# A change to a kernel

A Trainium2 kernel in raw Bass. Each change is traced through the code before it is run; then its result is given, and at the end why.

## The kernel

This version passes the check below. Parts that the changes do not touch are left out, as marked.

~~~python
from contextlib import ExitStack
import concourse.bass as bass
from concourse import mybir
F32 = mybir.dt.float32
BF16 = mybir.dt.bfloat16
ALU = mybir.AluOpType
ACT = mybir.ActivationFunctionType
X = mybir.AxisListType.X
P = 128
D = 128
BATCH = 2
T = 1024
NT = T // P
TILES = BATCH * NT
# ... lines 15 to 18 left out
A_HD = 4
A_V = 8
GROUPS = 8
TERM_Q = (0, 0, 1, 0, 1, 2)
TERM_K = (0, 1, 0, 2, 1, 0)
M_ROW = len(TERM_Q) * A_HD
H = 16
C = 64
HID = H * C
QKV = 4 * HID
# ... lines 29 to 32 left out
FT = 4
class Count:
    def __init__(self, sem, per, first=0):
        self.sem, self.per, self.first, self.n = sem, per, first, 0
    def at(self, it, k):
        return it * self.per + (self.first + k)
    def next(self, it):
        self.n += 1
# ... lines 41 to 53 stand in the diff
        ps_t = ctx.enter_context(nc.psum_tensor("a1_ps_t", [P, 2, FT * P], F32))
        ps_qk = ctx.enter_context(nc.psum_tensor("a1_ps_qk", [P, 2, 2, FT * P], F32))
        ps_v = ctx.enter_context(nc.psum_tensor("a1_ps_v", [P, FT * P], F32))
        ps_n = ctx.enter_context(nc.psum_tensor("a1_ps_n", [PROJ, E], F32))
        x_loaded = sem("x_loaded")
        first_loaded = sem("first_loaded")
        loaded = sem("loaded")
        filled = sem("filled")
# ... lines 62 to 67 left out
        qkv_taken = sem("qkv_taken", 3 * S)
# ... lines 69 to 75 left out
        piece = lambda s: slice(s * FT, (s + 1) * FT)
        cols = lambda s: slice(s * FT * P, (s + 1) * FT * P)
        first = ("ident", "w_attn")
        rest = [name for name in loads if name not in first]
        @block.sync
        def _(sp):
            sp.dma_start(x_all[:], a["x"]).then_inc(x_loaded.sem, 16)
            for name in rest[0::2]:
                sp.dma_start(k[name][:], a[name]).then_inc(loaded.sem, 16)
            sp.wait_ge(loaded.sem, 16 * len(rest))
        def parts(eng_ns, eng, step, rows, i, s):
            left = qk[:, i, cols(s)]
            for part in range(3):
                dst = rows[:, part, cols(s)]
                eng_ns.tensor_copy(dst, left).then_inc(step.sem, 1)
                eng.wait_ge(step.sem, step.next(0))
                if part < 2:
                    eng_ns.tensor_tensor(left, left, dst, ALU.subtract).then_inc(step.sem, 1)
                    eng.wait_ge(step.sem, step.next(0))
# ... lines 95 to 100 stand in the diff
            for s in range(S):
                nc.vector.tensor_tensor(xn[:, piece(s)], xn[:, piece(s)],
                                        st[:, 3, piece(s)].unsqueeze(2).broadcast_to([P, FT, D]), ALU.mult).then_inc(xn_ready.sem, 1)
            dve.wait_ge(loaded.sem, 16 * len(rest))
            lams = k["lams"]
            nc.vector.tensor_tensor(k["tmp"][:, 0:2, :], lams[:, 0:4:2, :], lams[:, 1:4:2, :], ALU.mult).then_inc(const_step.sem, 1)
            dve.wait_ge(const_step.sem, const_step.next(0))
            nc.vector.tensor_reduce(lams[:, 2, 0:2], k["tmp"][:, 0:2, :], X, ALU.add).then_inc(const_step.sem, 1)
            dve.wait_ge(const_step.sem, const_step.next(0))
            nc.vector.tensor_scalar(t32[:, 4, 0:1], k["temp"][:], CLAMP_MAX, None, ALU.min).then_inc(const_step.sem, 1)
            dve.wait_ge(const_step.sem, const_step.next(0))
            nc.vector.tensor_tensor(t32[:, 0, :], k["sim"][:], k["sim"][:], ALU.mult).then_inc(const_step.sem, 1)
            dve.wait_ge(const_step.sem, const_step.next(0))
            for s in range(S):
                dve.wait_ge(qkv_taken.sem, 3 * s + 1)
                parts(nc.vector, dve, q_step, rows_q, 0, s)
            dve.wait_ge(norm_psum.sem, 1)
            nc.vector.tensor_copy(t32[:, 1, :], ps_n[:]).then_inc(const_step.sem, 1)
            dve.wait_ge(const_step.sem, const_step.next(0))
            dve.wait_ge(norm_ready.sem, 1)
            nc.vector.tensor_scalar(t32[:, 3, :], t32[:, 2, :], 1e-12, None, ALU.max).then_inc(const_step.sem, 1)
            dve.wait_ge(const_step.sem, const_step.next(0))
            nc.vector.reciprocal(t32[:, 5, :], t32[:, 3, :]).then_inc(const_step.sem, 1)
            dve.wait_ge(const_step.sem, const_step.next(0))
            nc.vector.tensor_tensor(t32[:, 0, :], k["sim"][:], t32[:, 5, :], ALU.mult).then_inc(const_step.sem, 1)
            dve.wait_ge(const_step.sem, const_step.next(0))
            dve.wait_ge(exps_done.sem, 2)
            nc.vector.tensor_scalar(k["simn"][:], t32[:, 0, :], t32[:, 4, 1:2], None, ALU.mult).then_inc(const_step.sem, 1)
            dve.wait_ge(const_step.sem, const_step.next(0))
            nc.vector.tensor_tensor(k["tmp"][:, 3, 0:1], lams[:, 0, 0:1], lams[:, 0, 1:2], ALU.subtract).then_inc(const_step.sem, 1)
            dve.wait_ge(const_step.sem, const_step.next(0))
            nc.vector.tensor_scalar(k["lam"][:], k["tmp"][:, 3, 0:1], LAMBDA_INIT, None, ALU.add).then_inc(const_step.sem, 1)
            dve.wait_ge(const_step.sem, const_step.next(0))
            nc.vector.tensor_scalar(k["gamma8"][:], k["gamma"][:], 1.0 - LAMBDA_INIT, None, ALU.mult).then_inc(const_step.sem, 1)
            dve.wait_ge(const_step.sem, const_step.next(0))
            const_step.check()
        @block.gpsimd
        def _(pool):
# ... lines 139 to 144 stand in the diff
            for s in range(S):
                pool.wait_ge(qkv_taken.sem, 3 * s + 2)
                parts(nc.gpsimd, pool, k_step, rows_k, 1, s)
            pool.wait_ge(const_step.sem, 5)
            nc.gpsimd.tensor_tensor(t32[:, 2, :], t32[:, 1, :], k["ph"][0:PROJ, 0:E], ALU.pow).then_inc(norm_ready.sem, 1)
        @block.scalar
        def _(act):
            for name in first:
                act.dma_start(k[name][:], a[name]).then_inc(first_loaded.sem, 16)
            for name in rest[1::2]:
                act.dma_start(k[name][:], a[name]).then_inc(loaded.sem, 16)
            def copy_xnT(s):
# ... lines 157 to 162 stand in the diff
                act.wait_ge(qkv_psum.sem, 3 * s + 1)
                nc.scalar.activation(qk[:, 0, cols(s)], ps_qk[:, s % 2, 0], ACT.Copy, scale=1.0 / A_HD).then_inc(qkv_taken.sem, 1)
# ... lines 165 to 171 stand in the diff
        @block.tensor
        def _(pe):
            def turn(s):
                pe.wait_ge(xn_ready.sem, s + 1)
                if s >= 2:
                    pe.wait_ge(xnT_ready.sem, s - 1)
                for n in range(FT):
                    last = nc.tensor.transpose(ps_t[:, s % 2, n * P:(n + 1) * P], xn[:, s * FT + n, :], k["ident"][:])
                last.then_inc(xnT_psum.sem, 1)
            pe.wait_ge(first_loaded.sem, 16 * len(first))
            turn(0)
            for s in range(S):
# ... lines 184 to 186 left out
                for i in range(2):
                    if s >= 2:
                        pe.wait_ge(qkv_taken.sem, 3 * (s - 2) + i + 1)
                    nc.tensor.matmul(ps_qk[:, s % 2, i], k["w_attn"][:, i * D:(i + 1) * D], xnT[:, cols(s)],
                                     start=True, stop=True).then_inc(qkv_psum.sem, 1)
                if s >= 1:
                    pe.wait_ge(qkv_taken.sem, 3 * s)
# ... lines 194 to 197 left out
            pe.wait_ge(filled.sem, 3)
            pe.wait_ge(const_step.sem, 4)
            nc.tensor.matmul(ps_n[:], k["ones32"][:], t32[:, 0, :], start=True, stop=True).then_inc(norm_psum.sem, 1)
def layernorm_statistics(nc, dve, step, x, xn, sq, st, it):
    n = xn.shape[1]
    step.n = 0
    nc.vector.tensor_reduce(st[:, 0, :], x, X, ALU.add).then_inc(step.sem, 1)
    dve.wait_ge(step.sem, step.next(it))
    nc.vector.scalar_tensor_tensor(xn[:], st[:, 0, :].unsqueeze(2).broadcast_to([P, n, D]), -1.0 / D, x,
                                   ALU.mult, ALU.add).then_inc(step.sem, 1)
    dve.wait_ge(step.sem, step.next(it))
    nc.vector.tensor_tensor(sq[:], xn[:], xn[:], ALU.mult).then_inc(step.sem, 1)
    dve.wait_ge(step.sem, step.next(it))
# ... lines 211 to 273 stand in the diff
                pool.wait_ge(bias_step.sem, bias_step.next(0))
                if part < 2:
# ... lines 276 to 459 stand in the diff
    with ExitStack() as ctx:
        sb = lambda n, s, d=F32: ctx.enter_context(nc.sbuf_tensor("a3_" + n, s, d))
        sem = lambda n, per: Count(ctx.enter_context(nc.semaphore("a3_" + n)), per)
        sq = sb("sq", [P, TILES * HV, A_V])
        ms = sb("ms", [P, 4, TILES * HV])
        nrm = sb("nrm", [P, TILES * HV, A_V])
        nT = sb("nT", [P, TILES * P])
        ps_t = ctx.enter_context(nc.psum_tensor("a3_ps_t", [P, TILES * P], F32))
        ps_o = ctx.enter_context(nc.psum_tensor("a3_ps_o", [P, TILES, D], F32))
        stat_step = sem("stat_step", 4)
        root_ready = sem("root_ready", 1)
        scaled = sem("scaled", 2 * S)
# ... lines 472 to 476 left out
        piece = lambda s: slice(s * FT, (s + 1) * FT)
        heads = lambda s: slice(s * FT * HV, (s + 1) * FT * HV)
        cols = lambda s: slice(s * FT * P, (s + 1) * FT * P)
        @block.vector
        def _(dve):
            a = att[:].rearrange("p n (h c) -> p (n h) c", c=A_V)
            nc.vector.tensor_tensor(sq[:], a, a, ALU.mult).then_inc(stat_step.sem, 1)
            dve.wait_ge(stat_step.sem, 1)
            nc.vector.tensor_reduce(ms[:, 0, :], sq[:], X, ALU.add).then_inc(stat_step.sem, 1)
            dve.wait_ge(stat_step.sem, 2)
            nc.vector.tensor_scalar(ms[:, 1, :], ms[:, 0, :], 1.0 / A_V, EPS, ALU.mult, ALU.add).then_inc(stat_step.sem, 1)
            dve.wait_ge(root_ready.sem, 1)
            nc.vector.reciprocal(ms[:, 3, :], ms[:, 2, :]).then_inc(stat_step.sem, 1)
            dve.wait_ge(stat_step.sem, 4)
            for s in range(S):
                nc.vector.tensor_tensor(nrm[:, heads(s)], a[:, heads(s)],
                                        ms[:, 3, heads(s)].unsqueeze(2).broadcast_to([P, FT * HV, A_V]), ALU.mult).then_inc(scaled.sem, 1)
                dve.wait_ge(scaled.sem, 2 * s + 1)
                nc.vector.tensor_tensor(nrm[:, heads(s)], nrm[:, heads(s)],
                                        gamma8[:].unsqueeze(1).broadcast_to([P, FT * HV, A_V]), ALU.mult).then_inc(scaled.sem, 1)
            for s in range(S):
                dve.wait_ge(o_psum.sem, s + 1)
                nc.vector.tensor_tensor(x_all[:, piece(s)], ps_o[:, piece(s)], x_all[:, piece(s)], ALU.add).then_inc(added.sem, 1)
            dve.wait_ge(added.sem, S)
        @block.scalar
        def _(act):
            act.wait_ge(stat_step.sem, 3)
            nc.scalar.activation(ms[:, 2, :], ms[:, 1, :], ACT.Sqrt).then_inc(root_ready.sem, 1)
            for s in range(S):
                act.wait_ge(nT_psum.sem, s + 1)
                nc.scalar.copy(nT[:, cols(s)], ps_t[:, cols(s)]).then_inc(nT_ready.sem, 1)
        @block.tensor
        def _(pe):
            for s in range(S):
                pe.wait_ge(scaled.sem, 2 * s + 2)
# ... lines 512 to 520 left out
def phase_f(nc, tag, x_all, k, out_dram):
    S = TILES // FT
    with ExitStack() as ctx:
        sb = lambda n, s, d=F32: ctx.enter_context(nc.sbuf_tensor(f"{tag}_{n}", s, d))
        sem = lambda n, per: Count(ctx.enter_context(nc.semaphore(f"{tag}_{n}")), per)
        xn = sb("xn", [P, TILES, D])
        sq = sb("sq", [P, TILES, D])
# ... lines 528 to 552 left out
        exp_done = sem("exp_done", 1)
# ... lines 554 to 560 left out
        piece = lambda s: slice(s * FT, (s + 1) * FT)
# ... lines 562 to 640 left out
                    last = nc.tensor.transpose(ps_a[:, tile(n)], xn[:, n, :], k["ident"][:])
# ... lines 642 to 658 left out
                    last = nc.tensor.transpose(ps_a[0:E * R_PAD, tile(n)], down[:, n].rearrange("p e r -> p (e r)"), k["ident"][:])
# ... lines 660 to 672 left out
def phase_b(nc, x_all, k):
    ROWS = 4
    FIRST = C // 2
    CH = ([(0, j, FIRST) for j in range(0, FIRST, ROWS)] + [(0, j, C - j) for j in range(FIRST, C, ROWS)]
          + [(1, j, FIRST - j) for j in range(0, FIRST, ROWS)])
    N = len(CH)
# ... lines 679 to 681 left out
    IB = P // H
    Q_BANK, T_BANK, V_BANK, ACC_BANK = 0, 1, 2, 4
# ... lines 684 to 688 left out
    with ExitStack() as ctx:
        sb = lambda n, s, d=F32: ctx.enter_context(nc.sbuf_tensor("b_" + n, s, d))
        sem = lambda n, per: Count(ctx.enter_context(nc.semaphore("b_" + n)), per)
# ... lines 692 to 703 left out
        sq = p_ring[:, 1].rearrange("p (n d) -> p n d", n=TILES)
        ps = ctx.enter_context(nc.psum_tensor("b_ps", [P, 8, 512], F32))
# ... lines 706 to 721 left out
        exp_done = sem("exp_done", N)
# ... lines 723 to 735 left out
        def chunk(ring, c):
            half, j0, n = CH[c]
# ... lines 738 to 745 left out
        def values(c):
            j0 = CH[c][1]
            bank, j = V_BANK + j0 // FIRST, j0 % FIRST
            return ps[:, bank, j * H:(j + ROWS) * H].rearrange("p (j h) -> p j h", h=H)
        @block.vector
        def _(dve):
            def multiply(it, buf, c, first):
                half, j0, n = CH[c]
# ... lines 754 to 767 left out
            def maxima(it, half, last=False):
                q = ps[:, Q_BANK].rearrange("p (i h) -> p i h", h=H)
                t = ps[:, T_BANK].rearrange("p (i h) -> p i h", h=H)
                back = slice(C - 1, C - 1 - FIRST, -1) if half == 0 else slice(FIRST - 1, None, -1)
                at = lambda r: r[:].rearrange("p (h c) -> p c h", h=H)[:, back, :]
                dve.wait_ge(q_psum.sem, q_psum.at(it, half + 1))
                dve.wait_ge(scan_done.sem, scan_done.at(it, 4))
                if half == 1 and not last:
                    dve.wait_ge(key_taken.sem, key_taken.at(it + 1, 2))
                nc.vector.tensor_tensor(m[:, half], q, at(kmax), ALU.mult).then_inc(m_step.sem, 1)
                nc.vector.tensor_tensor(t, q, at(kmin), ALU.mult).then_inc(m_step.sem, 1)
                dve.wait_ge(m_step.sem, m_step.at(it, 3 * half + 2))
                nc.vector.tensor_tensor(m[:, half], t, m[:, half], ALU.max).then_inc(m_step.sem, 1)
# ... lines 781 to 816 left out
            for s in range(TILES // FT):
                piece = slice(s * FT, (s + 1) * FT)
# ... lines 819 to 834 left out
        def _(pool):
            def shift(it, c):
                half = CH[c][0]
# ... lines 838 to 875 left out
        def _(pe):
# ... lines 877 to 896 left out
            def vals(it, buf, part):
                linear(V_BANK + part, buf, 2, part).then_inc(v_psum.sem, 1)
            def add_up(ring, bank, c):
                half, j0, n = CH[c]
                rows = chunk(ring, c)
                for r in reversed(range(ROWS)) if n == ROWS else range(ROWS):
                    j = j0 + r
                    valid = min(FIRST, C - FIRST * half - j)
                    for b in range(0, valid, IB):
                        hi = min(valid, b + IB)
                        width = (hi - b) * H
# ... lines 908 to 918 left out
            def tile(it, buf, first, last):
                for c in range(N):
                    half = CH[c][0]
                    if c in BEGIN and not first:
                        pe.wait_ge(finish_step.sem, finish_step.at(it - 1, 2 * half + 2))
                    pe.wait_ge(exp_done.sem, exp_done.at(it, c + 1))
                    add_up(p_ring, ACC_BANK + 2 * half + 1, c).then_inc(p_summed.sem, 1)
# ... lines 926 to 946 left out
                    add_up(ev_ring, ACC_BANK + 2 * half, c).then_inc(ev_summed.sem, 1)
# ... lines 948 to 950 left out
                    last = nc.tensor.transpose(ps[:, ACC_BANK + s, n * P:(n + 1) * P], xn[:, s * FT + n, :], k["ident"][:])
# ... lines 952 to 963 left out
def build(nc, a, out):
    with ExitStack() as ctx, ExitStack() as ctx_a:
        sb = lambda n, s, d=F32: ctx.enter_context(nc.sbuf_tensor(n, s, d))
        sb_a = lambda n, s, d=F32: ctx_a.enter_context(nc.sbuf_tensor(n, s, d))
        x_all = sb("x_all", [P, TILES, D])
        k = {}
        for name, shape, dt in (
            ("ident", [P, P], F32), ("wT", [P, D], F32), ("wpT", [P, PROJ], F32), ("wdT", [P, E * R_PAD], F32),
            ("wu", [E * R_PAD, D], F32), ("bp", [PROJ, 1], F32), ("sim", [PROJ, E], F32), ("temp", [PROJ, 1], F32),
            ("rank4", [P, E], F32), ("wqkv", [P, 4, HID], F32), ("bo", [P, D], F32), ("wo", [P, HID // P, D], F32),
            ("reset_max", [P, HID // 2], BF16), ("reset_min", [P, HID // 2], BF16),
        ):
            k[name] = sb("k_" + name, shape, dt)
        loads = list(k)
        for name, shape in (("pw", [P, 64]), ("ph", [P, 64]), ("ones32", [PROJ, PROJ]), ("simn", [PROJ, E]), ("lam", [P, 1]),
                            ("gamma8", [P, A_V]), ("tmp", [P, 4, A_HD])):
            k[name] = sb("k_" + name, shape)
        k["ones3"] = sb("ones3", [3, P], BF16)
        k["bias3"] = sb("bias3", [3, 4, HID], BF16)
# ... lines 983 to 999 stand in the diff
        phase_b(nc, x_all, k)
        phase_f(nc, "f2", x_all, k, out)
def kernel(**inputs):
    import ml_dtypes
    import numpy as np
    import concourse.bacc as bacc
    from concourse.bass_utils import run_bass_kernel_spmd as run
    i = {n: np.asarray(v) for n, v in inputs.items()}
    A, B, F = "L0_attn_a_", "L0_attn_b_", "L0_ffn_"
    bf = ml_dtypes.bfloat16
    rows = lambda v, n=P: np.ascontiguousarray(np.broadcast_to(v, (n,) + v.shape))
    x = i[A + "x"]
    column = np.arange(HID).reshape(H, C)
    by_query = column[:, ::-1].T.reshape(HID)
    by_key = column.T.reshape(HID)
    arrays = {
        "x": x, "w_attn": i[A + "w_attn"], "w_proj": i[A + "w_proj"],
        "lams": rows(np.stack([i[A + "lambda_q1"], i[A + "lambda_k1"], i[A + "lambda_q2"], i[A + "lambda_k2"]])),
        "gamma": rows(i[A + "gamma"]),
# ... lines 1019 to 1025 stand in the diff
    wd = np.zeros((E, R_PAD, D), np.float32)
    wu = np.zeros((E, R_PAD, D), np.float32)
    for e in range(E):
        d, u = i[F + f"Wd{e}"], i[F + f"Wu{e}"]
        wd[e, :d.shape[0]] = d
        wu[e, :u.shape[1]] = u.T
    arrays["wdT"] = wd.reshape(E * R_PAD, D).T
    arrays["wu"] = wu.reshape(E * R_PAD, D)
    arrays["ident"] = np.eye(P, dtype=np.float32)
    arrays["ident_b"] = np.eye(P, dtype=np.float32).astype(bf)
# ... lines 1036 to 1052 stand in the diff
    arrays["reset_min"] = rows(np.where(first, BIG, -BIG).astype(bf))
    nc = bacc.Bacc("TRN2", target_bir_lowering=False, num_devices=1)
    feeds, args = {}, {}
    for name, v in arrays.items():
        v = np.ascontiguousarray(v)
        feeds[f"in_{name}"] = v
        args[name] = nc.dram_tensor(f"in_{name}", v.shape, mybir.dt.from_np(v.dtype), kind="ExternalInput").ap()
    args["x"] = args["x"].rearrange("b (n p) d -> p (b n) d", p=P)
    out = nc.dram_tensor("out", x.shape, F32, kind="ExternalOutput").ap()
# ... lines 1062 to 1064 left out
~~~

## The check

Each version is built for the chip and then run in the instruction-level simulator with its race detector on. The run must end, and the outputs must be finite and agree with the reference within bounds. A version can fail by a data race, a semaphore race, a deadlock, NaN or inf, wrong values, a read of memory that it has not written, or a refusal by the build. The simulator fills memory that was never written with NaN and refuses most reads of bytes that still belong to an earlier tile. The race detector takes semaphore waits and drains, with what follows from them, as order. Queue order serves between TensorE's matmuls and transposes, except in the row-tile case below; on another engine it does not order a compute instruction's write after an earlier compute instruction's read, whatever the distance. It also counts as data races, when nothing orders them, two engines on one PSUM bank and 32-partition quadrant, reads included; two matmuls from different row tiles of one tiling mode into one bank and quadrant; and two Pool instructions in which different Q7 cores both read or both write the same 16 partitions, the cores being counted from each operand's start partition. A wait on an engine's compute instruction covers its earlier compute instructions. Most reads of SBUF or PSUM bytes last written under another tensor's name are refused, padding included.

## Change 1, to the kernel above

~~~diff
--- before.py
+++ after.py
@@ -41,13 +41,12 @@
         return self.at(it, self.n)
     def check(self):
         assert self.n == self.per, (self.sem, self.n, self.per)
-def phase_a1(nc, a, loads, x_all, k, t32, rows_q, rows_k, v_nat):
+def phase_a1(nc, a, loads, x_all, k, t32, rows_q, rows_k, rq, rk, v1, sq):
     S = TILES // FT
     with ExitStack() as ctx:
         sb = lambda n, s, d=F32: ctx.enter_context(nc.sbuf_tensor("a1_" + n, s, d))
         sem = lambda n, per=0: Count(ctx.enter_context(nc.semaphore("a1_" + n)), per)
         xn = sb("xn", [P, TILES, D])
-        sq = sb("sq", [P, TILES, D])
         st = sb("st", [P, 4, TILES])
         xnT = sb("xnT", [P, TILES * P])
         qk = sb("qk", [P, 2, TILES * P])
@@ -95,6 +94,7 @@
         @block.vector
         def _(dve):
             nc.vector.memset(k["ones3"][:], 1.0)
+            nc.vector.memset(rq[:], 0.0)
             dve.wait_ge(x_loaded.sem, 16)
             layernorm_statistics(nc, dve, stat_step, x_all[:], xn, sq, st, 0)
             dve.wait_ge(rstd_ready.sem, 1)
@@ -139,6 +139,10 @@
             nc.gpsimd.memset(k["pw"][:], -0.5).then_inc(filled.sem, 1)
             nc.gpsimd.memset(k["ph"][:], 0.5).then_inc(filled.sem, 1)
             nc.gpsimd.memset(k["ones32"][:], 1.0).then_inc(filled.sem, 1)
+            nc.gpsimd.memset(v1[:], 0.0).then_inc(filled.sem, 1)
+            pool.wait_ge(filled.sem, 4)
+            nc.gpsimd.memset(v1[:, :, :, A_V:A_V + 1], 1.0).then_inc(filled.sem, 1)
+            nc.gpsimd.memset(rk[:], 1.0).then_inc(filled.sem, 1)
             pool.wait_ge(filled.sem, 3)
             pool.wait_ge(stat_step.sem, 5)
             nc.gpsimd.tensor_tensor(st[:, 3, :], st[:, 2, :], k["pw"][:, 0:TILES], ALU.pow).then_inc(rstd_ready.sem, 1)
@@ -157,6 +161,7 @@
                 act.wait_ge(xnT_psum.sem, s + 1)
                 nc.scalar.copy(xnT[:, cols(s)], ps_t[:, s % 2]).then_inc(xnT_ready.sem, 1)
             copy_xnT(0)
+            act.wait_ge(filled.sem, 5)
             for s in range(S):
                 if s + 1 < S:
                     copy_xnT(s + 1)
@@ -165,7 +170,7 @@
                 act.wait_ge(qkv_psum.sem, 3 * s + 2)
                 nc.scalar.copy(qk[:, 1, cols(s)], ps_qk[:, s % 2, 1]).then_inc(qkv_taken.sem, 1)
                 act.wait_ge(qkv_psum.sem, 3 * s + 3)
-                nc.scalar.copy(v_nat[:, piece(s)], ps_v[:].rearrange("p (n d) -> p n d", n=FT)).then_inc(qkv_taken.sem, 1)
+                nc.scalar.copy(v1[:, piece(s), :, 0:A_V], ps_v[:].rearrange("p (n v c) -> p n v c", n=FT, c=A_V)).then_inc(qkv_taken.sem, 1)
             act.wait_ge(const_step.sem, 3)
             nc.scalar.activation(k["lams"][:, 0, 0:2], k["lams"][:, 2, 0:2], ACT.Exp).then_inc(exps_done.sem, 1)
             nc.scalar.activation(t32[:, 4, 1:2], t32[:, 4, 0:1], ACT.Exp).then_inc(exps_done.sem, 1)
@@ -211,63 +216,82 @@
     nc.vector.tensor_reduce(st[:, 1, :], sq[:], X, ALU.add).then_inc(step.sem, 1)
     dve.wait_ge(step.sem, step.next(it))
     nc.vector.tensor_scalar(st[:, 2, :], st[:, 1, :], 1.0 / D, EPS, ALU.mult, ALU.add).then_inc(step.sem, 1)
-def phase_a2(nc, rows_q, rows_k, v_nat, att, k):
+def phase_a2(nc, rows_q, rows_k, rq, rk, v1, att, k):
     JOBS = BATCH * GROUPS
     with ExitStack() as ctx:
         sb = lambda n, s, d=F32: ctx.enter_context(nc.sbuf_tensor("a2_" + n, s, d))
-        sem = lambda n, per, first=0: Count(ctx.enter_context(nc.semaphore("a2_" + n)), per, first)
-        rq = sb("rq", [P, 2, T], BF16)
-        rk = sb("rk", [P, 2, T], BF16)
-        v1 = sb("v1", [P, NT, 2, 32])
-        negm = sb("negm", [P, NT, 4])
+        sem = lambda n, per=1: Count(ctx.enter_context(nc.semaphore("a2_" + n)), per)
+        negm = sb("negm", [P, 2, NT, 4])
         mrows = sb("mrows", [P, NT, P], BF16)
-        ex = sb("ex", [P, 2 * 4, T])
+        ex = sb("ex", [P, 3, 4, 512])
         o_sb = sb("o_sb", [P, T])
         rd = sb("rd", [P, NT, 4])
-        oh = sb("oh", [P, NT, 4, A_V])
-        turned = sb("turned", [P, NT, P])
-        bias_parts = sb("bias_parts", [1, 3, QKV], BF16)
+        oh = sb("oh", [P, NT * 2, 2, A_V])
+        bias_parts = sb("bias_parts", [P, 3, QKV // P], BF16)
         ps = ctx.enter_context(nc.psum_tensor("a2_ps", [P, 8, 512], F32))
-        ready = sem("ready", 3)
+        units = [(t, hh) for t in range(4) for hh in ((0, 1), (2, 3))] + [(t, (hh,)) for t in range(4, NT) for hh in range(4)]
+        groups = [(0, sbk) for sbk in range(4)] + [(1, sbk) for sbk in range(NT)]
+        U, G = len(units), len(groups)
+        STEPS = 4 * G
+        ST_SLOTS, ST_BANK, O_BANK, ITEM_BANK = 3, 0, 3, 4
+        EARLY, EARLY_ROWS, TURN_ITEM = 5, 3, 6
+        ready = sem("ready")
         scaled = sem("scaled", 2)
         bias_step = sem("bias_step", 5)
         bias_moved = ctx.enter_context(nc.semaphore("a2_bias_moved"))
-        units = [(t, (0, 1, 2, 3)) for t in range(4)] + [(t, hh) for t in range(4, NT) for hh in ((0, 1), (2, 3))]
-        steps = [(sbk, hh) for sbk in range(NT) for hh in range(4)]
-        Q_BANK, K_BANK, MAX_BANK, TURN_BANK, O_BANK = 4, 0, 0, 4, 6
-        rows_psum = sem("rows_psum", 3)
-        rows_sb = sem("rows_sb", 2)
-        sc_psum = sem("sc_psum", len(units))
-        max_done = sem("max_done", len(units))
-        max_step = sem("max_step", 5)
-        max_added = sem("max_added", 1)
-        v1_ready = sem("v1_ready", 1)
-        st_psum = sem("st_psum", len(steps))
-        exp_done = sem("exp_done", len(steps))
-        av_done = sem("av_done", len(steps))
-        o_copied = sem("o_copied", 1, 1)
-        oT_psum = sem("oT_psum", 1)
-        turned_ready = sem("turned_ready", 1)
-        out_step = sem("out_step", 7, 8)
+        spread = [ctx.enter_context(nc.semaphore(f"a2_spread{g}")) for g in range(GROUPS)]
+        SPREAD = 16 * 2 * 4 * len(TERM_Q)
+        item_psum = sem("item_psum")
+        item_taken = sem("item_taken")
+        split_step = sem("split_step", 5)
+        rows_added = sem("rows_added")
+        st_psum = sem("st_psum", STEPS)
+        exp_done = sem("exp_done", STEPS)
+        values_done = sem("values_done", G)
+        o_copied = sem("o_copied", 2)
+        divided = sem("divided", 2)
+        out_step = sem("out_step", 2)
         block = ctx.enter_context(nc.Block())
-        def base(u):
-            return 4 * ((u + 1) % 2)
-        def pair(bank):
-            return ps[:, bank:bank + 2, :].rearrange("p a b -> p (a b)")
-        def all_jobs(eng, job):
-            with eng.Fori(0, GROUPS - 1) as g:
-                job(g, 0, 2 * g, (g, 1, 2 * g + 1))
-                job(g, 1, 2 * g + 1, (g + 1, 0, 2 * g + 2))
-            job(GROUPS - 1, 0, JOBS - 2, (GROUPS - 1, 1, JOBS - 1))
-            job(GROUPS - 1, 1, JOBS - 1, None)
+        def items(n):
+            later = [("max", n + 1, u) for u in range(0 if n < 0 else EARLY, U) if n + 1 < JOBS]
+            if n >= 1:
+                later.insert(min(TURN_ITEM, len(later)), ("turn", n - 1, 0))
+            early = [("max", n + 2, u) for u in range(EARLY) if n + 2 < JOBS]
+            if n + 1 < JOBS:
+                early.insert(min(EARLY_ROWS, len(early)), ("rows", n + 1, 0))
+            return later + early
+        ITEMS = [item for n in range(-1, JOBS) for item in items(n)] + [("turn", JOBS - 1, 0)]
+        number = {item: i for i, item in enumerate(ITEMS)}
+        def item_banks(i):
+            return ps[:, ITEM_BANK + 2 * (i % 2):ITEM_BANK + 2 * (i % 2) + 2, :].rearrange("p a b -> p (a b)")
+        def queries_of(half, sbk):
+            lo = max(512 * half, sbk * P)
+            return lo, 512 * half + 512
         @block.gpsimd
         def _(pool):
+            def split(n):
+                pool.wait_ge(item_taken.sem, number[("max", n, U - 1)] + 1)
+                if n >= 1:
+                    pool.wait_ge(item_psum.sem, number[("rows", n - 1, 0)] + 1)
+                dst = mrows[:].rearrange("p n (h r) -> p n h r", h=4)
+                for part in range(3):
+                    rows = dst[:, :, :, M_ROW + part]
+                    nc.gpsimd.tensor_copy(rows, negm[:, n % 2]).then_inc(split_step.sem, 1)
+                    pool.wait_ge(split_step.sem, split_step.at(n, 2 * part + 1))
+                    if part < 2:
+                        nc.gpsimd.tensor_tensor(negm[:, n % 2], negm[:, n % 2], rows, ALU.subtract).then_inc(split_step.sem, 1)
+                        pool.wait_ge(split_step.sem, split_step.at(n, 2 * part + 2))
+            def combine(n):
+                g, b = n // BATCH, n % BATCH
+                pool.wait_ge(divided.sem, divided.at(n, 2))
+                nc.gpsimd.tensor_scalar(oh[:, :, 1, :], oh[:, :, 1, :], k["lam"][:], None, ALU.mult).then_inc(out_step.sem, 1)
+                pool.wait_ge(out_step.sem, out_step.at(n, 1))
+                dst = att[:, b * NT:(b + 1) * NT, g * 2 * A_V:(g + 1) * 2 * A_V].rearrange("p n (v c) -> p n v c", v=2)
+                heads = oh[:].rearrange("p (n v) s c -> p n v s c", n=NT)
+                nc.gpsimd.tensor_tensor(dst, heads[:, :, :, 0, :], heads[:, :, :, 1, :], ALU.subtract).then_inc(out_step.sem, 1)
             nc.gpsimd.memset(mrows[:], 0.0).then_inc(ready.sem, 1)
-            nc.gpsimd.memset(o_sb[:], 0.0).then_inc(ready.sem, 1)
-            nc.gpsimd.memset(v1[:, :, :, A_V + 1:], 0.0)
-            nc.gpsimd.memset(v1[:, :, :, A_V:A_V + 1], 1.0).then_inc(ready.sem, 1)
             nc.gpsimd.tensor_scalar(k["wqkv"][:, 0, :], k["wqkv"][:, 0, :], 0.125, None, ALU.mult).then_inc(scaled.sem, 1)
-            nc.gpsimd.tensor_scalar(k["bias"][:, 0:HID], k["bias"][:, 0:HID], 0.125, None, ALU.mult).then_inc(scaled.sem, 1)
+            nc.gpsimd.tensor_scalar(k["bias"][0:HID // 32, :], k["bias"][0:HID // 32, :], 0.125, None, ALU.mult).then_inc(scaled.sem, 1)
             pool.wait_ge(scaled.sem, 2)
             for part in range(3):
                 nc.gpsimd.tensor_copy(bias_parts[:, part, :], k["bias"][:]).then_inc(bias_step.sem, 1)
@@ -276,184 +300,187 @@
                     nc.gpsimd.tensor_tensor(k["bias"][:], k["bias"][:], bias_parts[:, part, :],
                                             ALU.subtract).then_inc(bias_step.sem, 1)
                     pool.wait_ge(bias_step.sem, bias_step.next(0))
+            pool.wait_ge(ready.sem, 1)
+            split(0)
+            for n in range(JOBS):
+                if n >= 1:
+                    combine(n - 1)
+                if n + 1 < JOBS:
+                    split(n + 1)
+            combine(JOBS - 1)
+            pool.wait_ge(out_step.sem, out_step.at(JOBS - 1, 2))
         @block.sync
         def _(sp):
+            def spread_rows(g):
+                for h in range(4):
+                    src = slice((4 * g + h) * A_HD, (4 * g + h + 1) * A_HD)
+                    for t in range(len(TERM_Q)):
+                        dst = slice(32 * h + t * A_HD, 32 * h + (t + 1) * A_HD)
+                        sp.dma_start(rq[dst, g], rows_q[src, TERM_Q[t]]).then_inc(spread[g], 16)
+                        sp.dma_start(rk[dst, g], rows_k[src, TERM_K[t]]).then_inc(spread[g], 16)
+            spread_rows(0)
             sp.wait_ge(bias_step.sem, 5)
             for part in range(3):
                 sp.dma_start(k["bias3"][part:part + 1].rearrange("p i c -> p (i c)"), bias_parts[:, part, :]).then_inc(bias_moved, 16)
+            for g in range(1, GROUPS):
+                spread_rows(g)
             sp.wait_ge(bias_moved, 48)
         @block.tensor
         def _(pe):
-            pe.wait_ge(ready.sem, 3)
-            def spread(g, b, it, sel, rows, bank):
-                for half in range(2):
-                    for part in range(3):
-                        last = nc.tensor.matmul(ps[:, bank + half, :], sel[:, part, bass.ds(g * P, P)],
-                                                rows[:, part, b * T + half * 512:b * T + half * 512 + 512],
-                                                start=part == 0, stop=part == 2)
-                last.then_inc(rows_psum.sem, 1)
-            def maxima_scores(b, it):
-                pe.wait_ge(rows_sb.sem, rows_sb.at(it, 2))
-                for u, (t, heads) in enumerate(units):
-                    if u >= 2:
-                        pe.wait_ge(max_done.sem, max_done.at(it, u - 1))
-                    n = (t + 1) * P
-                    banks = {hh: base(u) + i * (4 // len(heads)) for i, hh in enumerate(heads)}
-                    for c in range(0, n, 512):
-                        w = min(512, n - c)
-                        for hh in heads:
-                            r = slice(32 * hh, 32 * hh + 32)
-                            nc.tensor.matmul(ps[:, banks[hh] + c // 512, 0:w], rq[r, b, t * P:(t + 1) * P], rk[r, b, c:c + w],
-                                             start=True, stop=c + w < n)
-                    c = t * P
-                    for hh in heads:
-                        last = nc.tensor.matmul(ps[:, banks[hh] + c // 512, c % 512:c % 512 + P], k["ident_b"][:], k["mask"][:],
-                                                start=False, stop=True)
-                    last.then_inc(sc_psum.sem, 1)
-            def turn(it):
-                pe.wait_ge(o_copied.sem, o_copied.at(it, 0))
-                if not (isinstance(it, int) and it == JOBS):
-                    pe.wait_ge(max_done.sem, max_done.at(it, len(units) - 1))
+            def maximum_scores(n, u):
+                i = number[("max", n, u)]
+                g, b = n // BATCH, n % BATCH
+                t, heads = units[u]
+                if u == 0 and b == 0:
+                    pe.wait_ge(spread[g], SPREAD)
+                if i >= 2:
+                    pe.wait_ge(item_taken.sem, i - 1)
+                dst = item_banks(i)
+                width = (t + 1) * P
+                for at, hh in enumerate(heads):
+                    r = slice(32 * hh, 32 * hh + 32)
+                    for c in range(0, width, 512):
+                        w = min(512, width - c)
+                        nc.tensor.matmul(dst[:, 512 * at + c:512 * at + c + w], rq[r, g, b, t * P:(t + 1) * P], rk[r, g, b, c:c + w],
+                                         start=True, stop=c + w < width)
+                for at, hh in enumerate(heads):
+                    c = 512 * at + t * P
+                    last = nc.tensor.matmul(dst[:, c:c + P], k["ident_b"][:], k["mask"][:], start=False, stop=True)
+                last.then_inc(item_psum.sem, 1)
+            def maximum_rows(n):
+                i = number[("rows", n, 0)]
+                pe.wait_ge(item_taken.sem, i - 1)
+                pe.wait_ge(split_step.sem, split_step.at(n, 5))
                 for t in range(NT):
-                    last = nc.tensor.transpose(ps[:, TURN_BANK + t // 4, t % 4 * P:(t % 4 + 1) * P], o_sb[:, t * P:(t + 1) * P],
-                                               k["ident"][:])
-                last.then_inc(oT_psum.sem, 1)
-            def maxima_rows(it):
-                pe.wait_ge(max_step.sem, max_step.at(it, 5))
+                    last = nc.tensor.matmul(item_banks(i)[:, t * P:(t + 1) * P], mrows[:, t, :], k["ident_b"][:], start=True, stop=True)
+                last.then_inc(item_psum.sem, 1)
+            def turn(n):
+                i = number[("turn", n, 0)]
+                pe.wait_ge(item_taken.sem, i - 1)
+                pe.wait_ge(o_copied.sem, o_copied.at(n, 2))
                 for t in range(NT):
-                    last = nc.tensor.matmul(ps[:, MAX_BANK + t // 4, t % 4 * P:(t % 4 + 1) * P], mrows[:, t, :], k["ident_b"][:],
-                                            start=True, stop=True)
-                last.then_inc(rows_psum.sem, 1)
-            def scores(b, it, n):
-                sbk, hh = steps[n]
-                if n == 0:
-                    pe.wait_ge(max_added.sem, max_added.at(it, 1))
-                if n >= 3:
-                    pe.wait_ge(exp_done.sem, exp_done.at(it, n - 2))
+                    last = nc.tensor.transpose(item_banks(i)[:, t * P:(t + 1) * P], o_sb[:, t * P:(t + 1) * P], k["ident"][:])
+                last.then_inc(item_psum.sem, 1)
+            def item(kind, n, u):
+                if kind == "max":
+                    maximum_scores(n, u)
+                elif kind == "rows":
+                    maximum_rows(n)
+                else:
+                    turn(n)
+            def scores(n, at, hh):
+                g, b = n // BATCH, n % BATCH
+                half, sbk = groups[at]
+                s = STEPS * n + 4 * at + hh
+                if at == 0 and hh == 0:
+                    pe.wait_ge(rows_added.sem, n + 1)
+                if s >= ST_SLOTS:
+                    pe.wait_ge(exp_done.sem, s - ST_SLOTS + 1)
                 r = slice(32 * hh, 32 * hh + 32)
-                width = T - sbk * P
-                bank = 2 * (n % 3)
-                for c in range(0, width, 512):
-                    w = min(512, width - c)
-                    last = nc.tensor.matmul(ps[:, bank + c // 512, 0:w], rk[r, b, sbk * P:(sbk + 1) * P],
-                                            rq[r, b, sbk * P + c:sbk * P + c + w], start=True, stop=c > 0)
-                    if c == 0:
-                        last = nc.tensor.matmul(ps[:, bank, 0:P], k["ident_b"][:], k["mask_t"][:], start=False, stop=True)
+                lo, hi = queries_of(half, sbk)
+                diagonal = lo == sbk * P
+                dst = ps[:, ST_BANK + s % ST_SLOTS]
+                last = nc.tensor.matmul(dst[:, 0:hi - lo], rk[r, g, b, sbk * P:(sbk + 1) * P], rq[r, g, b, lo:hi],
+                                        start=True, stop=not diagonal)
+                if diagonal:
+                    last = nc.tensor.matmul(dst[:, 0:P], k["ident_b"][:], k["mask_t"][:], start=False, stop=True)
                 last.then_inc(st_psum.sem, 1)
-            def values(it, sbk):
-                if sbk == 0:
-                    pe.wait_ge(v1_ready.sem, v1_ready.at(it, 1))
-                pe.wait_ge(exp_done.sem, exp_done.at(it, 4 * sbk + 4))
-                t0 = sbk * P
-                for lo, hi in ((0, 512), (512, T)):
-                    lo = max(lo, t0)
-                    if lo < hi:
-                        for hh in range(4):
-                            last = nc.tensor.matmul(ps[32 * hh:32 * hh + 32, O_BANK + lo // 512, lo % 512:(hi - 1) % 512 + 1],
-                                                    v1[:, sbk, hh // 2, :], ex[:, 4 * (sbk % 2) + hh, lo - t0:hi - t0],
-                                                    start=sbk == 0, stop=sbk == (3 if hi == 512 else NT - 1))
-                            if hi == T:
-                                last.then_inc(av_done.sem, 1)
-            def job(g, b, it, following):
-                maxima_scores(b, it)
-                maxima_rows(it)
-                turn(it)
-                for n in range(len(steps)):
-                    if 2 * (n % 3) == TURN_BANK and n < 3:
-                        pe.wait_ge(turned_ready.sem, turned_ready.at(it, 1))
-                    scores(b, it, n)
-                    if n >= 4 and n % 4 == 3:
-                        values(it, n // 4 - 1)
-                values(it, NT - 1)
-                if following:
-                    spread(*following, k["sel_q"], rows_q, Q_BANK)
-                    spread(*following, k["sel_k"], rows_k, K_BANK)
-            spread(0, 0, 0, k["sel_q"], rows_q, Q_BANK)
-            spread(0, 0, 0, k["sel_k"], rows_k, K_BANK)
-            assert base(len(units) - 1) != TURN_BANK == base(len(units) - 2)
-            all_jobs(pe, job)
-            turn(JOBS)
+            def values(n, at):
+                g, b = n // BATCH, n % BATCH
+                half, sbk = groups[at]
+                pe.wait_ge(exp_done.sem, exp_done.at(n, 4 * at + 4))
+                if sbk == 0 and (n >= 1 or half == 1):
+                    pe.wait_ge(o_copied.sem, 2 * n + half)
+                lo, hi = queries_of(half, sbk)
+                for hh in range(4):
+                    last = nc.tensor.matmul(ps[32 * hh:32 * hh + 32, O_BANK, lo - 512 * half:512],
+                                            v1[:, b * NT + sbk, 2 * g + hh // 2, :], ex[:, (G * n + at) % 3, hh, 0:hi - lo],
+                                            start=sbk == 0, stop=sbk == (3 if half == 0 else NT - 1))
+                last.then_inc(values_done.sem, 1)
+            pe.wait_ge(ready.sem, 1)
+            for kind, job, u in items(-1):
+                item(kind, job, u)
+            for n in range(JOBS):
+                todo = items(n)
+                given = 0
+                for at in range(G):
+                    for hh in range(4):
+                        scores(n, at, hh)
+                        while given < len(todo) and given * STEPS < (4 * at + hh + 1) * len(todo):
+                            if todo[given][0] == "turn" and at < 2:
+                                break
+                            item(*todo[given])
+                            given += 1
+                    if at >= 1:
+                        values(n, at - 1)
+                    elif n >= 1:
+                        values(n - 1, G - 1)
+            values(JOBS - 1, G - 1)
+            turn(JOBS - 1)
         @block.scalar
         def _(act):
-            def rows(b, it):
-                act.wait_ge(rows_psum.sem, rows_psum.at(it, 1))
-                nc.scalar.copy(rq[:, b, :], pair(Q_BANK)).then_inc(rows_sb.sem, 1)
-                act.wait_ge(rows_psum.sem, rows_psum.at(it, 2))
-                nc.scalar.activation(rk[:, b, :], pair(K_BANK), ACT.Identity, bias=k["one_rows"][:]).then_inc(rows_sb.sem, 1)
-            def take_turned(it):
-                act.wait_ge(oT_psum.sem, oT_psum.at(it, 1))
-                act.wait_ge(out_step.sem, out_step.at(it - 1, 0))
-                nc.scalar.copy(turned[:].rearrange("p n c -> p (n c)"), pair(TURN_BANK)).then_inc(turned_ready.sem, 1)
-            def job(g, b, it, following):
-                for n, (sbk, hh) in enumerate(steps):
-                    act.wait_ge(st_psum.sem, st_psum.at(it, n + 1))
-                    if n >= 8:
-                        act.wait_ge(av_done.sem, av_done.at(it, n - 7))
-                    width = T - sbk * P
-                    nc.scalar.activation(ex[:, n % 8, 0:width], pair(2 * (n % 3))[:, 0:width], ACT.Exp).then_inc(exp_done.sem, 1)
-                    if n == 0:
-                        take_turned(it)
-                act.wait_ge(av_done.sem, av_done.at(it, len(steps)))
-                nc.scalar.copy(o_sb[:], pair(O_BANK)).then_inc(o_copied.sem, 1)
-                if following:
-                    rows(*following[1:])
-            act.sem_inc(o_copied.sem, 1)
-            rows(0, 0)
-            all_jobs(act, job)
-            take_turned(JOBS)
+            def copy_o(n, half):
+                act.wait_ge(values_done.sem, values_done.at(n, 4 if half == 0 else G))
+                if n >= 1:
+                    act.wait_ge(item_psum.sem, number[("turn", n - 1, 0)] + 1)
+                nc.scalar.copy(o_sb[:, 512 * half:512 * half + 512], ps[:, O_BANK]).then_inc(o_copied.sem, 1)
+            for n in range(JOBS):
+                for at, (half, sbk) in enumerate(groups):
+                    for hh in range(4):
+                        s = STEPS * n + 4 * at + hh
+                        act.wait_ge(st_psum.sem, s + 1)
+                        if G * n + at >= 3 and hh == 0:
+                            act.wait_ge(values_done.sem, G * n + at - 2)
+                        lo, hi = queries_of(half, sbk)
+                        nc.scalar.activation(ex[:, (G * n + at) % 3, hh, 0:hi - lo], ps[:, ST_BANK + s % ST_SLOTS, 0:hi - lo],
+                                             ACT.Exp).then_inc(exp_done.sem, 1)
+                    if at == 0 and n >= 1:
+                        copy_o(n - 1, 1)
+                    if at == 4:
+                        copy_o(n, 0)
+            copy_o(JOBS - 1, 1)
         @block.vector
         def _(dve):
-            dve.wait_ge(ready.sem, 3)
-            dve.sem_inc(out_step.sem, out_step.first)
-            def maxima(g, b, it, first=False):
-                if not first:
-                    dve.wait_ge(av_done.sem, av_done.at(it, 0))
-                nc.vector.tensor_copy(
-                    v1[:, :, :, 0:A_V],
-                    v_nat[:, b * NT:(b + 1) * NT, bass.ds(g * 2 * A_V, 2 * A_V)].rearrange("p n (v c) -> p n v c", v=2)
-                ).then_inc(v1_ready.sem, 1)
-                for u, (t, heads) in enumerate(units):
-                    dve.wait_ge(sc_psum.sem, sc_psum.at(it, u + 1))
-                    n = (t + 1) * P
-                    src = ps[:, base(u):base(u) + 4, :].rearrange("p (h a) c -> p h (a c)", h=len(heads))[:, :, 0:n]
-                    nc.vector.tensor_reduce(negm[:, t, heads[0]:heads[-1] + 1], src, X, ALU.max, negate=True).then_inc(max_done.sem, 1)
-                dve.wait_ge(max_done.sem, max_done.at(it, len(units)))
-                max_step.n = 0
-                for part in range(3):
-                    dst = mrows[:].rearrange("p n (h r) -> p n h r", h=4)[:, :, :, M_ROW + part]
-                    nc.vector.tensor_copy(dst, negm[:]).then_inc(max_step.sem, 1)
-                    dve.wait_ge(max_step.sem, max_step.next(it))
-                    if part < 2:
-                        nc.vector.tensor_tensor(negm[:], negm[:], dst, ALU.subtract).then_inc(max_step.sem, 1)
-                        dve.wait_ge(max_step.sem, max_step.next(it))
-                max_step.check()
-                dve.wait_ge(rows_psum.sem, rows_psum.at(it, 3))
-                nc.vector.tensor_tensor(rq[:, b, :], rq[:, b, :], pair(MAX_BANK), ALU.add).then_inc(max_added.sem, 1)
-            def normalise(g, b, it):
-                dve.wait_ge(turned_ready.sem, turned_ready.at(it + 1, 1))
-                out_step.n = 0
-                o4 = turned[:].rearrange("p n (h c) -> p n h c", h=4)
-                nc.vector.reciprocal(rd[:], o4[:, :, :, A_V]).then_inc(out_step.sem, 1)
-                dve.wait_ge(out_step.sem, out_step.next(it))
-                sub1 = rd[:].rearrange("p n (v s) -> p n v s", s=2)[:, :, :, 1]
-                nc.vector.tensor_scalar(sub1, sub1, k["lam"][:], None, ALU.mult).then_inc(out_step.sem, 1)
-                dve.wait_ge(out_step.sem, out_step.next(it))
-                for n in range(0, NT, 2):
-                    nc.vector.tensor_tensor(oh[:, n:n + 2], o4[:, n:n + 2, :, 0:A_V],
-                                            rd[:, n:n + 2].unsqueeze(3).broadcast_to([P, 2, 4, A_V]),
-                                            ALU.mult).then_inc(out_step.sem, 1)
-                    dve.wait_ge(out_step.sem, out_step.next(it))
-                oh5 = oh[:].rearrange("p n (v s) c -> p n v s c", s=2)
-                dst = att[:, b * NT:(b + 1) * NT, bass.ds(g * 2 * A_V, 2 * A_V)].rearrange("p n (v c) -> p n v c", v=2)
-                nc.vector.tensor_tensor(dst, oh5[:, :, :, 0, :], oh5[:, :, :, 1, :], ALU.subtract).then_inc(out_step.sem, 1)
-                dve.wait_ge(out_step.sem, out_step.next(it))
-                out_step.check()
-            def job(g, b, it, following):
-                if following:
-                    maxima(*following)
-                normalise(g, b, it)
-            maxima(0, 0, 0, True)
-            all_jobs(dve, job)
+            def maximum(n, u):
+                i = number[("max", n, u)]
+                t, heads = units[u]
+                dve.wait_ge(item_psum.sem, i + 1)
+                if u == 0 and n >= 2:
+                    dve.wait_ge(split_step.sem, split_step.at(n - 2, 5))
+                src = item_banks(i).rearrange("p (h c) -> p h c", h=len(heads))[:, :, 0:(t + 1) * P]
+                nc.vector.tensor_reduce(negm[:, n % 2, t, heads[0]:heads[-1] + 1], src, X, ALU.max,
+                                        negate=True).then_inc(item_taken.sem, 1)
+            def add_rows(n):
+                g, b = n // BATCH, n % BATCH
+                i = number[("rows", n, 0)]
+                dve.wait_ge(item_psum.sem, i + 1)
+                nc.vector.tensor_tensor(rq[:, g, b, :], rq[:, g, b, :], item_banks(i), ALU.add).then_inc(item_taken.sem, 1)
+                dve.wait_ge(item_taken.sem, i + 1)
+                dve.sem_inc(rows_added.sem, 1)
+            def divide(n):
+                i = number[("turn", n, 0)]
+                dve.wait_ge(item_psum.sem, i + 1)
+                if n >= 1:
+                    dve.wait_ge(out_step.sem, out_step.at(n - 1, 2))
+                o = item_banks(i).rearrange("p (a c) -> p a c", c=32)
+                d = rd[:].rearrange("p n h -> p (n h)")
+                nc.vector.reciprocal(d, o[:, :, A_V]).then_inc(divided.sem, 1)
+                dve.wait_ge(divided.sem, divided.at(n, 1))
+                nc.vector.tensor_tensor(oh[:].rearrange("p n s c -> p (n s) c"), o[:, :, 0:A_V],
+                                        d.unsqueeze(2).broadcast_to([P, NT * 4, A_V]), ALU.mult).then_inc(divided.sem, 1)
+                dve.wait_ge(divided.sem, divided.at(n, 2))
+                dve.sem_inc(item_taken.sem, 1)
+            def item(kind, n, u):
+                if kind == "max":
+                    maximum(n, u)
+                elif kind == "rows":
+                    add_rows(n)
+                else:
+                    divide(n)
+            for n in range(-1, JOBS):
+                for kind, job, u in items(n):
+                    item(kind, job, u)
+            divide(JOBS - 1)
 def phase_a3(nc, x_all, att, w_proj, ident, gamma8):
     S = TILES // FT
     HV = D // A_V
@@ -983,17 +1010,19 @@
         t32 = sb("t32", [PROJ, 6, E])
         for name, shape, dt in (
             ("w_attn", [P, 3 * D], F32), ("w_proj", [P, D], F32), ("ident_b", [P, P], BF16), ("mask", [P, P], BF16),
-            ("mask_t", [P, P], BF16), ("sel_q", [P, 3, GROUPS * P], BF16), ("sel_k", [P, 3, GROUPS * P], BF16),
-            ("one_rows", [P, 1], F32), ("bias", [1, QKV], F32), ("lams", [P, 4, A_HD], F32), ("gamma", [P, A_V], F32),
+            ("mask_t", [P, P], BF16),
+            ("bias", [P, QKV // P], F32), ("lams", [P, 4, A_HD], F32), ("gamma", [P, A_V], F32),
         ):
             k[name] = sb_a("k_" + name, shape, dt)
             loads.append(name)
         rows_q = sb_a("rows_q", [P, 3, BATCH * T], BF16)
         rows_k = sb_a("rows_k", [P, 3, BATCH * T], BF16)
-        v_nat = sb_a("v_nat", [P, TILES, D])
+        rq = sb_a("rq", [P, GROUPS, BATCH, T], BF16)
+        rk = sb_a("rk", [P, GROUPS, BATCH, T], BF16)
+        v1 = sb_a("v1", [P, TILES, GROUPS * 2, 32])
         att = sb_a("att", [P, TILES, D])
-        phase_a1(nc, a, loads, x_all, k, t32, rows_q, rows_k, v_nat)
-        phase_a2(nc, rows_q, rows_k, v_nat, att, k)
+        phase_a1(nc, a, loads, x_all, k, t32, rows_q, rows_k, rq, rk, v1, att)
+        phase_a2(nc, rows_q, rows_k, rq, rk, v1, att, k)
         phase_a3(nc, x_all, att, k["w_proj"], k["ident"], k["gamma8"])
         ctx_a.close()
         phase_f(nc, "f1", x_all, k, None)
@@ -1019,7 +1048,7 @@
         "wT": i[F + "W"].T, "wpT": i[F + "Wp"].T, "bp": i[F + "bp"][:, None], "sim": i[F + "sim"],
         "temp": rows(i[F + "temp"], PROJ),
         "wqkv": np.stack([i[B + "Wq"][:, by_query], i[B + "Wk"][:, by_key], i[B + "Wv"][:, by_key], i[B + "Wk"]], 1),
-        "bias": np.concatenate([i[B + "bq"][by_query], i[B + "bk"][by_key], i[B + "bv"][by_key], i[B + "bk"]])[None],
+        "bias": np.concatenate([i[B + "bq"][by_query], i[B + "bk"][by_key], i[B + "bv"][by_key], i[B + "bk"]]).reshape(P, QKV // P),
         "bo": rows(i[B + "bo"]),
         "wo": i[B + "Wo"][by_query].reshape(HID // P, P, D).transpose(1, 0, 2),
     }
@@ -1036,17 +1065,6 @@
     later = np.triu(np.ones((P, P), np.float32), 1)
     arrays["mask"] = (NEG * later).astype(bf)
     arrays["mask_t"] = (NEG * later.T).astype(bf)
-    for name, terms in (("sel_q", TERM_Q), ("sel_k", TERM_K)):
-        sel = np.zeros((P, 3, GROUPS, 4, 32), np.float32)
-        for g in range(GROUPS):
-            for h in range(4):
-                for t, part in enumerate(terms):
-                    for d in range(A_HD):
-                        sel[(4 * g + h) * A_HD + d, part, g, h, t * A_HD + d] = 1.0
-        arrays[name] = sel.reshape(P, 3, GROUPS * P).astype(bf)
-    one = np.zeros((4, 32, 1), np.float32)
-    one[:, M_ROW:M_ROW + 3] = 1.0
-    arrays["one_rows"] = one.reshape(P, 1)
     arrays["rank4"] = rows(np.arange(E, 0, -1).astype(np.float32))
     first = (np.arange(HID // 2) % C == 0)
     arrays["reset_max"] = rows(np.where(first, -BIG, BIG).astype(bf))
~~~

### Trace

1. Hunks in order.
 - a1 signature: `v_nat` goes; `rq, rk, v1, sq` come in, and `sq` is now `att`.
 - DVE gains a memset of `rq`. Pool gains memsets of `v1`, its ones column and `rk`, so `filled` reaches 6.
 - ACT waits `filled` 5 and copies V into `v1`.
 - a2 is rewritten: PSUM banks 0-2 hold scores, 3 the output, 4-7 two item slots. Rows arrive by DMA, and Pool does split and combine.
 - build: `sel_*`, `one_rows` and `v_nat` go; `bias` becomes [128, 32]; `rq`, `rk` and `v1` are 32 KiB each.
 - Host: `bias` is reshaped and the selectors go.

2. Space, bytes per partition.
 - Outer: `x_all` 8192; `wqkv` 16384; `wo` 4096; resets 2048; `bias3` 8192; `ident`, `wT`, `wu`, `bo` 2048; `wdT`, `wpT`, `ones32` at most 1536; `pw`, `ph`, `ones3` 768; small ones about 400. Sum about 43.7 kB.
 - a-scope: `w_attn` and `w_proj` 2048, masks and `ident_b` 768, small 224, rows 24576, `rq`/`rk`/`v1` 98304, `att` 8192. Sum 134112.
 - a1: 8192+256+8192+16384 = 33024. a2: 256+2048+24576+4096+128+1024+192 = 32320.
 - The peak is about 210.8 kB. The Trainium skill's SBUF page gives 224 KiB less 16 KiB of scratch, 212992 bytes. About 2 KB remain, enough for padding of small tensors. PSUM is 8 banks in both phases.

3. a1 `filled`. All six increments come from Pool. The ones memset follows `pool.wait_ge(filled.sem, 4)`, so its overlap with the zero memset is ordered. ACT's `filled` 5 covers both before the copy to `v1[..., 0:A_V]`. Shapes are [128,4,16,8] on both sides. PE's `filled` 3 still means `ones32`. No wait in the added Pool lines depends on another engine, so no cycle.

4. Who writes `rq` and `rk` first? Whole-tensor memsets under those names in a1, then DMA rows 32h..32h+23 in a2. The memsets have no wait inside a1; the phase boundary orders them, as it must for `rows_q`, which ACT-fed engines write in a1 and a2 reads. Rows 24-31 stay 0 in `rq` and 1.0 in `rk`, so maxima see 0 there, and later `-max` times 1. Rows 27-31 get zeros from `mrows`.

5. Spread DMA: `rq[dst, g]` is [4,2,1024], the source [4,2048]; the bias move is [128,32] into [1,4096]. Element counts match (8192 and 4096), in the same order, each side's partitions in dim 0. Whether the builder wants equal shapes is not shown; no printed line refuses it. `SPREAD` = 16·2·4·6 = 768, and 48 DMAs per group add 768; each group has its own semaphore, awaited only at its total, so no partial count is used.

6. Bias: the first 1024 values fill partitions 0-31, and `HID // 32` = 32. The scale waits (`scaled` 2) precede the split; the DMA waits `bias_step` 5. Closed.

7. Item list. U = 8+16 = 24. items(-1): max(0,0..23), max(1,0..2), rows 0, max(1,3..4). items(1): max(2,5..10), turn 0, max(2,11..23), max(3,0..2), rows 2, max(3,3..4). items(14): max(15,..) with turn 13, then rows 15. items(15): turn 14. PE and DVE walk the same order. PE's `item_taken >= i - 1` means item i-2 has been consumed, and slots alternate banks 4-5 and 6-7. Does a pair mix row tiles in one bank? Head `at` writes at 512·at, one bank each, so no. For t=7 one head fills two banks from one row tile; the mask goes to the second.

8. Can `item_taken` be counted out of order by `dve.sem_inc`? In `divide` it follows the wait on `divided.at(n, 2)`, a later DVE instruction than every earlier reduce, so those increments have landed. `rows_added` follows a wait on `item_taken` i+1. Both closed.

9. `negm` slots. max(2,0) waits `split_step.at(0,5)` = 5 before overwriting slot 0. split(1) reads slot 1 after item_taken reaches max(1,23). The copies and subtractions wait at 1,2,3,4,5. `mrows` is rewritten only after `rows` n-1 has completed on PE.

10. Pool cycle? Order is split 0, split 1, combine 0, split 2, combine 1. rows 2 in items(1) needs split 2, hence combine 0, hence turn 0; turn 0 stands at index 6 of items(1), earlier. `divide(1)` needs `out_step` 2, combine 0, already passed. No cycle.

11. Scores and exp: job 0, s=3 waits `exp_done` 1; mid-job s=23 waits 21; the last, s=767, waits 765. Bank s%3 is therefore free, even though row tiles differ. Half 1, sbk 2: lo=512, no mask; sbk 5: lo=640, width 384, mask on the first 128. `ex` group 3 waits `values_done` 1, which frees slot 0.

12. Output bank 3. values(n,0) waits `o_copied` 2n, values(n,4) waits 2n+1, so ACT's read and PE's write never overlap. copy_o(n,0) runs after the exps of at=4 and needs values(n,3), issued at the end of PE's at=4, plus turn n-1. For 26 items, index 6 is issued once 12 steps are reached, at=2; for 21 items at 14 steps, at=3; for job 15 at at=2. All precede at=5, whose scores would need ACT. copy_o(n-1,1), after at=0, needs values(n-1,11), which PE issues at the end of at=0. No deadlock. `start=sbk == 0` covers all 512 columns of each quadrant, so accumulation is sound.

13. Turn and divide. `o` is 32 blocks of 32, (t,h); column 8 is the row sum from the ones column. `oh` [16,2,8] flattens to 32 in the same order. The reciprocal of `rd` waits for the previous multiply through `divided.at(n-1,2)`, and `oh` for Pool through `out_step.at(n-1,2)`. Pool touches only SBUF. Combine gives head0/d0 minus lam·head1/d1, as before, into disjoint `att` blocks; the final `out_step` wait covers the last write.

14. `att` as `sq`: a1 uses it as scratch under its own name; a2's 16 combines overwrite all of it.

15. Weighing. No fault was found. The riskiest access is the `rq` update by DVE against PE and DMA, closed by `pe.wait_ge(spread[g], SPREAD)` and the `item_psum` wait in `add_rows`. Remaining doubts are the unequal DMA shapes and the 2 KB of space. The forecast is a pass.

Verdict before the run: it passes the check (chance of passing: 77 in 100).

### Result

The version passed the check. It also gave the right result on a Trainium2 chip.

## Why change 1 passed

A near version deadlocked:

~~~text
DeadlockException: Deadlock detected!
simulate(): machine quiescent with 47 timeline(s) still parked — deadlock:
  core 0 I-5842: parked on SemWait { wait: SyncWait { sync_type: semaphore, id: 136, ant_name: Some("a2_o_copied"), wait_mode: sem_ge_imm, wait_value: Some(30), wait_reg: None }, receive_overhead_ns: 29 }
  core 0 I-608: parked on Sem
~~~

From that version to this one:

~~~diff
--- before.py
+++ after.py
@@ -407,5 +407,7 @@
                     for hh in range(4):
                         scores(n, at, hh)
-                        while given * STEPS < (4 * at + hh + 1) * len(todo) and given < len(todo):
+                        while given < len(todo) and given * STEPS < (4 * at + hh + 1) * len(todo):
+                            if todo[given][0] == "turn" and at < 2:
+                                break
                             item(*todo[given])
                             given += 1
~~~

The tightest place is `turn(14)` in job 15. `items(15)` holds only that one item: no maxima remain, so `min(TURN_ITEM, len(later))` is 0. The pacing test is then 0 * 48 < 1 * 1, true already at `at` 0, `hh` 0.

`turn(14)` waits `o_copied.at(14, 2)` = 30. The 30th increment is `copy_o(14, 1)`, which ACT runs after the exps of `at` 0 in job 15, once `values(14, 11)` is done. PE issues those values at the end of `at` 0, by `values(n - 1, G - 1)`.

The line `if todo[given][0] == "turn" and at < 2:` with its `break` holds the turn until `at` 2, after those values. In the other jobs the pacing alone puts it at `at` 2 (26 items) or `at` 3 (21 items), so the break matters only in job 15.

The near version lacks it. PE parks on the turn in front of the values that ACT's copy needs, and ACT never raises the count. The message shows a park on `a2_o_copied` with `wait_value: Some(30)`, the value that this turn waits for. `values(15, 0)` waits for 30 too, by `2 * n + half`, but PE issues it only at the end of `at` 1, behind the turn. Its second entry is cut off; likely it is another engine held up by PE. The rule comes from the code: a queue must not wait on a count that its own later instruction feeds.

The trace in hindsight. The forecast was right. Step 12 decided it: it puts job 15's turn "at at=2" and the values before it at the end of `at` 0, which is the order that avoids the near version's deadlock. It neither quotes the `at < 2` break that produces this nor writes down the turn's wait on 30, and step 15 names the `rq` update as the riskiest access instead.

Its counts hold: index 6 falls at 12 steps for 26 items and 14 for 21; the trace's space figures add up to 210800 bytes, of which its 1536 and 400 rest in part on sizes that are not printed.

Step 4's phase boundary and step 5's acceptance of unequal DMA shapes rested on unseen lines or the builder. The result settles both, and the space doubt, for this version in the check and on the chip run.

To carry over. When work of one job is interleaved into the next job's loop by a pacing formula, recompute the position for the last, shortest list, and check that each inserted wait comes after the same engine's instructions that its count depends on.
